# A change to a kernel

A Trainium2 kernel in raw Bass. Each change is traced through the code before it is run; then its result is given, and at the end why.

## The reference

~~~python
import numpy as np
import jax
import jax.numpy as jnp
def _softmax(x, axis=-1):
    return jax.nn.softmax(x, axis=axis)
def _gelu(x):
    return jax.nn.gelu(x, approximate=True)
def _silu(x):
    return jax.nn.silu(x)
def _sigmoid(x):
    return jax.nn.sigmoid(x)
def _layernorm(x, axis=-1, eps=1e-05):
    m = jnp.mean(x, axis=axis, keepdims=True)
    v = jnp.var(x, axis=axis, keepdims=True)
    return (x - m) / jnp.sqrt(v + eps)
def _scatter_add(tgt, idx, src, axis=0):
    return tgt.at[idx].add(src)
def _segment_sum(src, seg, n):
    return jax.ops.segment_sum(src, seg, n)
kernel_name = 'mk_adj_preln_d1_adj_r2_28c775'
def setup_inputs(seed: int=0):
    np.random.seed(seed)
    _w = jnp.asarray
    def _rec_inputs():
        import jax
        import jax.numpy as jnp
        _gk = jax.random.key(seed)
        x = -0.000929 + 1 * jax.random.normal(jax.random.fold_in(_gk, 1), (8192, 128), jnp.float32)
        _a = jax.random.bernoulli(jax.random.fold_in(_gk, 2), 0.000976562, (8192, 8192))
        _af = _a.astype(jnp.float32)
        adj = _af
        return (x, adj)
    x, adj = _rec_inputs()
    def _L0_gnn_setup():
        import jax, jax.numpy as jnp
        import numpy as np
        N, D = (4096, 128)
        EDGE_PROB = 0.005
        COS_EPS = 1e-08
        key = jax.random.key(seed)
        kx, ka = jax.random.split(key)
        x = jax.random.normal(kx, (N, D), dtype=jnp.float32)
        adj = (jax.random.uniform(ka, (N, N)) < EDGE_PROB).astype(jnp.float32)
        return {'t': jnp.float32(0.0), 'x': x, 'adj': adj, 'alpha': jnp.float32(0.5), 'beta': jnp.float32(1.0)}
    _L0_gnn_all = _L0_gnn_setup()
    _L0_gnn_in = {k: v for k, v in _L0_gnn_all.items() if k in ('t', 'alpha', 'beta')}
    del _L0_gnn_all
    return {'x': x, 'adj': adj, 'L0_gnn_t': _L0_gnn_in['t'], 'L0_gnn_alpha': _L0_gnn_in['alpha'], 'L0_gnn_beta': _L0_gnn_in['beta']}
def reference(x, adj, L0_gnn_t, L0_gnn_alpha, L0_gnn_beta):
    import jax
    import jax.numpy as jnp
    def _L0_gnn_ref(t, x, adj, alpha, beta):
        import jax, jax.numpy as jnp
        import numpy as np
        N, D = (4096, 128)
        EDGE_PROB = 0.005
        COS_EPS = 1e-08
        deg = jnp.clip(adj.sum(axis=1), 1.0)
        dis = deg ** (-0.5)
        adj_norm = dis[:, None] * adj * dis[None, :]
        diffusion = adj_norm @ x - x
        norms = jnp.maximum(jnp.linalg.norm(x, axis=-1), COS_EPS)
        sim = x @ x.T / (norms[:, None] * norms[None, :])
        attn = jax.nn.softmax(beta * sim * adj, axis=1)
        attn = jax.lax.stop_gradient(attn)
        return diffusion + jax.nn.sigmoid(alpha) * (attn @ x - x)
    h = jnp.maximum(_layernorm(x, axis=-1), 0.0)
    x = x + _L0_gnn_ref(L0_gnn_t, h, adj, L0_gnn_alpha, L0_gnn_beta)
    return x
_drawn_inputs = setup_inputs
def setup_inputs(seed=0):
    import zlib
    import numpy as np
    out = dict(_drawn_inputs(seed))
    spreads = {}
    factors = {}
    for name, (base, spread) in spreads.items():
        noise = np.random.default_rng([zlib.crc32(name.encode()), seed]).standard_normal(out[name].shape)
        drawn = base * np.exp(spread * noise) if base else spread * noise
        out[name] = jnp.asarray(drawn.astype(out[name].dtype))
    for name, factor in factors.items():
        out[name] = (out[name] * factor).astype(out[name].dtype)
    return out
~~~

## The kernel

This version passes the check below. Parts that the changes do not touch are left out, as marked.

~~~python
import numpy as np
import concourse.bass as bass
from concourse import mybir
P = 128
LN_EPS = 1e-5
COS_EPS = 1e-8
LN_SCALE = 14 * 0.6931471805599453
def gnn_block_kernel(nc, x, adj, alpha, beta, out):
    fp32 = mybir.dt.float32
    fp16 = mybir.dt.float16
    bf16 = mybir.dt.bfloat16
    fp8 = mybir.dt.float8e4
# ... lines 13 to 15 left out
    AX = mybir.AxisListType
    N = x.shape[0]
    TILES = N // P
    CH, Q, W, C, B = 4, 4, 4, 32, 4
    PT = 8
    PW = PT * P
    HALF = 512
    PANELS = TILES // PT
    UNITS = PANELS * TILES
    CHUNKS = PANELS * CH
    BLOCKS = CHUNKS * W
    GW = 16 * P
    HS = P + 2
    XS, ES = 2, 4
# ... lines 30 to 42 stand in the diff
    ADDED = (3, 4, 5)
    RUN_OF = {k: r for r, (p, k0, k1) in enumerate(RUNS) for k in range(k0, k1)}
    SUM_UNITS = [n for n in range(8, UNITS) if n % B in (0, 3) and n != 72 or n % B == 2 and 142 <= n < 182][:8 * CHUNKS]
    DONE = [[((0, 1), False), ((2, 3), True), ((4, 5), False), ((6, 7), True)],
            [((0, 1), False), ((2, 3), True), ((4, 5), True), ((6,), False), ((7,), True)]]
    STORES = [[(0, 4), (4, 8)], [(0, 4), (4, 6), (6, 8)]]
    def slot_of(n):
        return (n + sum(1 for m in AHEAD if m <= n)) % 2
    x_v = x.rearrange("(ch q w c b) d -> ch q c w (b d)", ch=CH, q=Q, w=W, c=C, b=B)
    x_again_v = x.rearrange("(p t r) d -> p r t d", t=PT, r=P)
    out_v = out.rearrange("(p t r) d -> p r t d", t=PT, r=P)
    adj_v = adj.rearrange("(p a c) j -> p c a j", a=32, c=C)
# ... lines 55 to 60 left out
    with ctx:
# ... lines 62 to 65 left out
        def sem(name):
            return ctx.enter_context(nc.semaphore(name))
        arena = sb("arena", [P, 4 * 4096], fp32)
        uT_hi = sb("uT_hi", [P, N], fp16)
# ... lines 70 to 77 left out
        ones32 = sb("ones32", [1, P], fp32)
        same_c = sb("same_c", [P, P], fp32)
        ab_row = sb("ab_row", [1, 2], fp32)
        ab = sb("ab", [P, 2], fp32)
        ebias = sb("ebias", [P, 2], fp32)
        gate = sb("gate", [P, 1], fp32)
        gate_tmp = sb("gate_tmp", [P, 2], fp32)
        neg_1_gate = sb("neg_1_gate", [P, 1], fp32)
# ... lines 86 to 88 left out
        gz = sb("gz", [P, TILES], fp32)
        mv = sb("mv", [P, TILES, 2], fp32)
        va = sb("va", [P, TILES], fp32)
        vb = sb("vb", [P, TILES], fp32)
        vc = sb("vc", [P, TILES], fp32)
        bits_bias = sb("bits_bias", [P, 1], fp32)
        rstd = sb("rstd", [P, TILES], fp32)
        shift = sb("shift", [P, TILES], fp32)
        ssq = sb("ssq", [P, TILES], fp32)
        rnorm = sb("rnorm", [P, TILES], fp32)
        cos_ps = ps("cos_ps", [P, 2, PW], fp32)
        top_ps = ps("top_ps", [P, 4, HALF], fp32)
        ab_ps = top_ps[:, 3, 0:2]
# ... lines 102 to 105 left out
        late_ps = top_ps[:, 3, 256:512]
# ... lines 107 to 109 left out
        rows8 = [arena[:, 4096 * (3 - s):4096 * (4 - s)].bitcast(fp8).rearrange("p (a l) -> p a l", l=HALF)
# ... lines 111 to 115 left out
        x_st = asb[:, :, :].rearrange("p s d -> p (s d)")[:, P:P + N].rearrange("p (s d) -> p s d", d=P)
# ... lines 117 to 133 left out
        slot8 = [s.bitcast(fp8).rearrange("p (w i b) -> p w i b", w=W, b=B) for s in slots]
        slotw = [s.bitcast(u32) for s in slots]
        SL = len(slots)
        hp = ustage[:, 0:2 * PW].rearrange("p (k t d) -> p k t d", k=2, d=P)
        o2 = ptmp[:, :].rearrange("p (k t d) -> p k t d", k=2, d=P)
        acc2 = [cos_ps[:, :, :].rearrange("p a (t k) -> p (a t) k", k=2 * P),
                top_ps[:, :, :].rearrange("p a (t k) -> p (a t) k", k=2 * P)]
        def tile_sums(panel, t):
            return acc2[0][:, 0, :] if (panel, t) == (PANELS - 1, PT - 1) else acc2[panel % 2][:, t, :]
        consts_ready = sem("consts_ready")
        ab_loaded = sem("ab_loaded")
# ... lines 145 to 152 stand in the diff
        ln_ready = sem("ln_ready")
        relu_done = sem("relu_done")
        hvar_ready = sem("hvar_ready")
        norm_root = sem("norm_root")
        rnorm_ready = sem("rnorm_ready")
# ... lines 158 to 161 left out
        u_ready = sem("u_ready")
        u1_ready = sem("u1_ready")
        uT_done = sem("uT_done")
# ... lines 165 to 168 left out
        rows_loaded = [sem(f"rows_loaded{s}") for s in range(RS)]
# ... lines 170 to 192 left out
        base_loaded = [sem(f"base_loaded{s}") for s in range(2)]
        out_ready = sem("out_ready")
        out_stored = [sem(f"out_stored{s}") for s in range(2)]
# ... lines 196 to 220 stand in the diff
            for m in range(BLOCKS):
# ... lines 222 to 229 stand in the diff
                    h_stored(half)
                    for g in range(2):
                        for q in range(Q):
                            sp.dma_start(h_again[half][C * q:C * (q + 1), 16 * g:16 * (g + 1), :].rearrange("c (w b) d -> c w (b d)", b=B),
                                         h_v[2 * half + g, q]).then_inc(h_back[half], 16)
            sp.wait_ge(rows_summed, 8 * CHUNKS)
            for w in range(W):
                sp.wait_ge(at_stored[w], 16 * CHUNKS)
            for k in range(CHUNKS):
                if k == 1:
                    sp.wait_ge(x_done, UNITS)
                elif k == 2:
                    sp.wait_ge(elo_done, UNITS)
                elif k >= 3 and k < SL:
                    sp.wait_ge(y_scaled, 8 * (k - 2))
                if k >= SL:
                    before = k - SL
                    if before % CH == CH - 1:
                        sp.wait_ge(tiles_done, PT // 2 * (before // CH + 1))
                    else:
                        sp.wait_ge(at_used, (CH - 1) * (before // CH) + before % CH + 1)
                sp.dma_start(slotw[k % SL], at_dram[ORDER.index((k // CH, k % CH))]).then_inc(at_loaded[k % SL], 16)
        @block.gpsimd
        def _(pool):
            nc.gpsimd.memset(ones32[:, :], 1.0)
            nc.gpsimd.memset(bits_bias[:, :], 0.5 * 0.6931471805599453 * (127 - 0.045))
            nc.gpsimd.memset(h1[:, :, P:HS], 1.0)
            nc.gpsimd.memset(ident32[:, :], 0.0).then_inc(consts_ready, 1)
            pool.wait_ge(consts_ready, 1)
            nc.gpsimd.affine_select(out=ident32[:, :], in_=ident32[:, :], compare_op=ALU.not_equal, fill=1.0,
                                    base=0, pattern=[[-1, P]], channel_multiplier=1).then_inc(consts_ready, 1)
            def load_rows(k, part):
                panel, ch = ORDER[k]
# ... lines 263 to 305 stand in the diff
            def var_root(g):
# ... lines 307 to 337 stand in the diff
                if run in (0, 2, 6):
                    groups = {0: 1, 2: 2, 6: CH}[run]
                    for g in range(groups):
                        act.wait_ge(h_kept[g], 16 * Q)
                    act.wait_ge(hlo_ready, 4 * groups)
                    act.wait_ge(u_ready, 2 * groups - 1)
                t0 = panel * PT
                for k, n in ((0, 3), (1, 3), (2, 2)):
# ... lines 346 to 352 stand in the diff
                    copy_acc(run)
                act.wait_ge(x_done, n + 1)
                if n >= ES:
                    act.wait_ge(attn_done, n - ES + 1)
                nc.scalar.activation(ehi[:, n % ES, :], xm[:, n % XS, :], ACT.Exp, bias=ebias[:, 0:1],
                                     scale=ab[:, 1:2]).then_inc(ehi_done, 1)
                if n >= XS:
# ... lines 360 to 375 stand in the diff
            def load_base(panel):
                act.dma_start(hp[:, panel % 2, :, :], h_again_v[panel]).then_inc(base_loaded[panel % 2], 16)
                act.dma_start(o2[:, panel % 2, :, :], x_again_v[panel]).then_inc(base_loaded[panel % 2], 16)
            act.wait_ge(dis_ready, 1)
            for g in range(FOURS):
                if g % 8 == 0:
                    act.wait_ge(h_back[g // 8], 16 * 2 * Q)
                if g >= 4:
                    act.wait_ge(y_ready, g - 3)
                for t in range(4):
                    s = g * 4 + t
                    last = nc.scalar.activation(y32[:, g % 4, t * P:(t + 1) * P], h_again[s // 32][:, s % 32, :], ACT.Copy,
                                                scale=dis2[:, s:s + 1])
                last.then_inc(y_scaled, 1)
# ... lines 390 to 393 left out
            for panel in range(PANELS):
                for part, (t0, t1) in enumerate(STORES[panel == PANELS - 1]):
                    act.wait_ge(out_ready, 2 * panel + part + 1)
# ... lines 397 to 403 left out
        def _(dve):
            chain = [0]
            def link(ins):
                chain[0] += 1
                ins.then_inc(vec_chain, 1)
                dve.wait_ge(vec_chain, chain[0])
            def refine_root(value, root, tmp, to):
                for step in range(3):
                    link(nc.vector.scalar_tensor_tensor(out=tmp, in0=value, scalar=-0.5, in1=root, op0=ALU.mult, op1=ALU.mult))
                    link(nc.vector.tensor_tensor(tmp, tmp, root, ALU.mult))
                    last = nc.vector.scalar_tensor_tensor(out=root if step < 2 else to, in0=tmp, scalar=1.5, in1=root,
                                                          op0=ALU.add, op1=ALU.mult)
                    if step < 2:
                        link(last)
                return last
            dve.wait_ge(consts_ready, 2)
            link(nc.vector.tensor_reduce(out=same_c[:, 0:C], in_=ident32[:, :].rearrange("p (q c) -> p c q", q=Q), axis=AX.X, op=ALU.add))
# ... lines 421 to 455 stand in the diff
            def square_sums(g):
                of = slice(16 * g, 16 * (g + 1))
                halves = hstats.rearrange("p s (k m) -> p s k m", m=3)
                link(nc.vector.tensor_copy(hmeans, halves[:, :, :, 1]))
                link(nc.vector.tensor_tensor(hmeans, halves[:, :, :, 1], hmeans, ALU.mult))
# ... lines 461 to 472 stand in the diff
                    link(nc.vector.tensor_copy(near, root))
                link(nc.vector.scalar_tensor_tensor(out=tmp, in0=value, scalar=-0.5, in1=near, op0=ALU.mult, op1=ALU.mult))
                link(nc.vector.tensor_tensor(tmp, tmp, near, ALU.mult))
                last = nc.vector.scalar_tensor_tensor(out=near if step < 2 else to, in0=tmp, scalar=1.5, in1=near,
                                                      op0=ALU.add, op1=ALU.mult)
                if done is None:
                    link(last)
                else:
                    last.then_inc(done, 1)
                    dve.wait_ge(done, 1)
            def late_var(g):
                of = slice(16 * g, 16 * (g + 1))
                link(mean_var(g))
                link(nc.vector.tensor_copy(late_ps[:, 0:16], mv[:, of, 1]))
                nc.vector.tensor_scalar(va[:, of], late_ps[:, 0:16], LN_EPS, None, ALU.add).then_inc(var_ready, 1)
                dve.wait_ge(var_ready, g + 1)
            def late_scale(g, step):
                of = slice(16 * g, 16 * (g + 1))
                if step == 0:
                    dve.wait_ge(std_ready, g + 1)
                late_step(va[:, of], vb[:, of], vc[:, of], rstd[:, of], step)
            def late_shift(g):
                of = slice(16 * g, 16 * (g + 1))
# ... lines 496 to 502 stand in the diff
                    dve.wait_ge(norm_root, g + 1)
                late_step(ssq[:, of], vb[:, of], vc[:, of], rnorm[:, of], step)
            def first_unit_rows():
                dve.wait_ge(rnorm_ready, 1)
                nc.vector.tensor_tensor(unit[0], x_st[:, 0:8, :], rnorm[:, 0:8].unsqueeze(2).to_broadcast([P, 8, P]),
                                        ALU.mult).then_inc(u_ready, 1)
            def late_unit_rows(hb):
                of = slice(8 * hb, 8 * (hb + 1))
                if hb > READY:
                    dve.wait_ge(uT_done, hb)
                link(nc.vector.tensor_copy(late_ps[:, 16:24], rnorm[:, of]))
                nc.vector.tensor_tensor(unit[hb], x_st[:, of, :], late_ps[:, 16:24].unsqueeze(2).to_broadcast([P, 8, P]),
                                        ALU.mult).then_inc(u_ready, 1)
                dve.wait_ge(u_ready, hb)
# ... lines 517 to 540 stand in the diff
                    dve.wait_ge(at_stored[w], 16 * k)
                nc.vector.transpose(at_words[:, w, :].rearrange("p (a r) -> p a r", r=32),
                                    rows_words[k % RS][:, :, 32 * w:32 * (w + 1)]).then_inc(at_ready, 1)
            def sum_rows(k, part):
                if part == 0:
                    dve.wait_ge(rows_loaded[k % RS], 16 * Q * (k // RS + 1))
                of = slice(64 * (k % 4) + 8 * part, 64 * (k % 4) + 8 * (part + 1))
                nc.vector.tensor_reduce(out=pairs_ps[:, of], in_=rows_pairs[k % RS][:, 8 * part:8 * (part + 1), :],
                                        axis=AX.X, op=ALU.add).then_inc(rows_summed, 1)
            def sum_bytes(batch):
# ... lines 551 to 563 left out
                for col, part in parts:
                    last = nc.vector.tensor_reduce(out=rowsums[:, col:col + 32], in_=part, axis=AX.XY, op=ALU.add)
                last.then_inc(rowsums_ready, 1)
# ... lines 567 to 570 left out
            def add_acc(run):
# ... lines 572 to 575 left out
                for k, n in ((0, 3), (1, 3), (2, 2)):
                    of = slice(t0 + 3 * k, t0 + 3 * k + n)
                    last = nc.vector.tensor_tensor(asb[:, of, 0:P + 1], top_ps[:, k, 0:n * HS].rearrange("p (t d) -> p t d", d=HS)[:, :, 0:P + 1],
                                                   asb[:, of, 0:P + 1], ALU.add)
                last.then_inc(acc_added, 1)
            def clip_deg():
                dve.wait_ge(deg_done, 1)
                for k in range(4):
                    on = slice(C * k, C * (k + 1))
                    nc.vector.tensor_scalar(degs[on, TILES:2 * TILES], deg_ps[on, :, k],
                                            1.0 / EIGHT, 1.0, ALU.mult, ALU.max).then_inc(deg_ready, 1)
# ... lines 587 to 591 left out
            def late_dis(step):
                if step == 0:
                    dve.wait_ge(deg_root, 1)
                    dve.wait_ge(deg_in_place, Q)
                late_step(degs[:, :], dis2[:, :], small[:, :], dis2[:, :], step, dis_ready if step == 2 else None)
            def masked(n):
                m = n // B
                dve.wait_ge(at_ready, m + 1)
                dve.wait_ge(cos_done, n + 1)
                if n >= XS:
# ... lines 602 to 614 stand in the diff
                masked(n)
                for run in ADDED:
                    if n == 16 * RUNS[run][2] + LAG - 1:
                        add_acc(run)
                if n % B == 1 and n // B + 1 < BLOCKS:
                    turn(n // B + 1)
                elif n in SUM_UNITS:
                    piece = SUM_UNITS.index(n)
                    sum_rows(piece // 8, piece % 8)
                if n in XSTATS:
# ... lines 625 to 645 stand in the diff
                    sum_bytes(n // TILES - 1)
                elif n % TILES == TILES - 10 and n > 2 * TILES:
                    sum_bytes(n // TILES)
# ... lines 649 to 664 left out
            for panel in range(PANELS):
# ... lines 666 to 669 left out
                for t in range(PT):
                    u = panel * PT + t
                    last = nc.vector.scalar_tensor_tensor(out=o[:, t, :], in0=asb[:, u, 0:P], scalar=gz[:, u:u + 1],
                                                          in1=o[:, t, :], op0=ALU.mult, op1=ALU.add)
                link(last)
                for tiles, store in DONE[panel == PANELS - 1]:
                    done += 1
                    dve.wait_ge(tiles_done, done)
                    for part in range(2):
                        for t in tiles:
                            last = nc.vector.scalar_tensor_tensor(out=o[:, t, :], in0=tile_sums(panel, t)[:, part * P:(part + 1) * P],
# ... lines 681 to 685 left out
                    if store:
                        last.then_inc(out_ready, 1)
        @block.tensor
        def _(pe):
            pe.wait_ge(ab_loaded, 32)
            pe.wait_ge(consts_ready, 1)
            nc.tensor.matmul(ab_ps, ones32[0:1, :], ab_row[0:1, :], start=True, stop=True).then_inc(ab_bcast, 1)
            pe.wait_ge(consts_ready, 2)
            def transposed(hb, slot):
                if hb == 1:
                    pe.wait_ge(u1_ready, 1)
# ... lines 697 to 707 left out
            def cosines(n):
# ... lines 709 to 718 left out
                for m, (mine, src) in enumerate(((uT_hi, uT_hi), (uT_hi, uT_lo), (uT_lo, uT_hi))):
                    for q in range(2):
                        last = nc.tensor.matmul(cos_ps[:, slot_of(n), q * HALF:(q + 1) * HALF].rearrange("p (w z) -> p w z", w=W),
                                                own(mine, s), columns(src, panel, q),
                                                start=(m == 0), stop=(m == 2), skip_group_check=True)
                last.then_inc(cos_done, 1)
# ... lines 725 to 731 left out
            def degrees_to_tiles():
                pe.wait_ge(place_ready, Q)
                pe.wait_ge(deg_ready, 4)
                for b in range(B):
                    last = nc.tensor.matmul(top_ps[:, 3, 256 + TILES * b:256 + TILES * (b + 1)],
                                            place[:, b].rearrange("k q c -> k (q c)"), degs[:, TILES:2 * TILES],
                                            start=(b == 0), stop=True, skip_group_check=True)
                last.then_inc(deg_moved, 1)
            def sums(n):
# ... lines 741 to 743 left out
                first, final = n == 16 * k0, n == 16 * k1 - 1
# ... lines 745 to 757 left out
                for t in range(PT):
# ... lines 759 to 761 left out
                    nc.tensor.matmul(top_ps[:, bank, col:col + P + 1], head, h1[:, s, 0:P + 1],
                                     start=(first and t % 3 == 0), stop=final, skip_group_check=True)
                    nc.tensor.matmul(top_ps[:, bank, col:col + P], head, hlo[:, s, :],
                                     start=False, stop=final, skip_group_check=True)
# ... lines 766 to 777 stand in the diff
                    if n in AHEAD:
                        pe.wait_ge(x_done, n - 1)
                        transposed(AHEAD[n], (slot_of(n) + 1) % 2)
# ... lines 781 to 783 left out
            for k in range(CHUNKS):
# ... lines 785 to 797 left out
                if ch < CH - 1:
                    for j in range(16):
                        if panel == 0 and j % 4 == 0:
                            pe.wait_ge(y_ready, 4 * ch + j // 4 + 1)
                        for t in range(PT):
                            last = one(j, t)
                    last.then_inc(at_used, 1)
                else:
                    if panel == 0:
                        pe.wait_ge(y_ready, FOURS)
                    for tiles, _ in DONE[panel == PANELS - 1]:
                        for j in range(16):
                            for t in tiles:
                                last = one(j, t)
                        last.then_inc(tiles_done, 1)
# ... lines 813 to 828 left out
~~~

## The check

Each version is built for the chip and then run in the instruction-level simulator with its race detector on. The run must end, and the outputs must be finite and agree with the reference within bounds. A version can fail by a data race, a semaphore race, a deadlock, NaN or inf, wrong values, a read of memory that it has not written, or a refusal by the build. The simulator fills memory that was never written with NaN and refuses most reads of bytes that still belong to an earlier tile.

## Change 1, to the kernel above

~~~diff
--- before.py
+++ after.py
@@ -30,13 +30,14 @@
     HB = TILES // 8
     READY = 2
     WARM = 24
+    KEPT_WARM = 9
     LAG = 3
     RS = 3
     EIGHT = 56
     PAIR = 256 * EIGHT
     FOURS = TILES // 4
     MAGIC = 1.5 * 2.0 ** 23
-    AHEAD = {23: 2, 31: 3, 67: 4, 79: 5, 99: 6, 107: 7}
+    AHEAD = {27: 2, 31: 3, 87: 4, 91: 5, 107: 6, 111: 7}
     ORDER = [(0, 0), (1, 0), (1, 1), (2, 1), (2, 0), (0, 1), (0, 2), (0, 3), (1, 2), (1, 3), (2, 2), (2, 3)]
     ORDER += [(p, ch) for p in range(3, PANELS) for ch in range(CH)]
     RUNS = [(0, 0, 1), (1, 1, 3), (2, 3, 5), (0, 5, 8), (1, 8, 10), (2, 10, 12)] + [(p, CH * p, CH * (p + 1)) for p in range(3, PANELS)]
@@ -145,8 +146,15 @@
         ab_bcast = sem("ab_bcast")
         ab_copied = sem("ab_copied")
         alpha_exp = sem("alpha_exp")
-        scalars_ready = sem("scalars_ready")
         x_loaded = [sem(f"x_loaded{g}") for g in range(CH)]
+        rows_first = sem("rows_first")
+        means_ready = sem("means_ready")
+        centred = sem("centred")
+        root_chain = sem("root_chain")
+        rstd_ready = sem("rstd_ready")
+        first_scaled = sem("first_scaled")
+        second_scaled = sem("second_scaled")
+        uT_head = sem("uT_head")
         vec_chain = sem("vec_chain")
         var_ready = sem("var_ready")
         std_ready = sem("std_ready")
@@ -196,25 +204,30 @@
         block = ctx.enter_context(nc.Block())
         @block.sync
         def _(sp):
-            sp.dma_start(ab_row[0:1, 0:1], alpha).then_inc(ab_loaded, 16)
-            sp.dma_start(ab_row[0:1, 1:2], beta).then_inc(ab_loaded, 16)
             def load_x(g, q):
                 sp.dma_start(x_st[C * q:C * (q + 1), 16 * g:16 * (g + 1), :].rearrange("c (w b) d -> c w (b d)", b=B),
                              x_v[g, q]).then_inc(x_loaded[g], 16)
             def keep_h(g):
-                sp.wait_ge(relu_done, 16 * (g + 1))
+                if g == 0:
+                    sp.wait_ge(first_scaled, 1)
+                    sp.wait_ge(second_scaled, 8)
+                else:
+                    sp.wait_ge(relu_done, 16 * g)
                 for q in range(Q):
                     sp.dma_start(h_v[g, q], x_st[C * q:C * (q + 1), 16 * g:16 * (g + 1), :].rearrange("c (w b) d -> c w (b d)", b=B)
                                  ).then_inc(h_kept[g], 16)
-            for g in range(2):
-                load_x(g, 0)
-                load_x(g, 1)
+            load_x(0, 0)
+            load_x(0, 1)
+            sp.dma_start(ab_row[0:1, 0:1], alpha).then_inc(ab_loaded, 16)
+            sp.dma_start(ab_row[0:1, 1:2], beta).then_inc(ab_loaded, 16)
+            sp.wait_ge(x_loaded[0], 16 * Q)
+            for q in range(Q):
+                load_x(1, q)
             sp.wait_ge(rows_loaded[0], 16 * Q)
             for g in range(2, CH):
                 for q in range(Q):
                     load_x(g, q)
             keep_h(0)
-            keep_h(1)
             def h_stored(half):
                 sp.wait_ge(h_kept[2 * half], 16 * Q)
                 sp.wait_ge(h_kept[2 * half + 1], 16 * Q)
@@ -222,8 +235,8 @@
                 w = m % W
                 sp.wait_ge(at_ready, m + 1)
                 sp.dma_start(at_dram[m // W, :, 1024 * w:1024 * (w + 1)], at_words[:, w, :]).then_inc(at_stored[w], 16)
-                if m in (14, 21):
-                    keep_h(2 if m == 14 else 3)
+                if m in (6, 19, 25):
+                    keep_h({6: 1, 19: 2, 25: 3}[m])
                 if m // W in (CHUNKS - 3, CHUNKS - 2) and w == W - 1:
                     half = m // W - (CHUNKS - 3)
                     sp.wait_ge(rows_summed, 8 * (m // W + 1))
@@ -263,43 +276,70 @@
                 q = part
                 pool.dma_start(rows8[k % RS][C * q:C * (q + 1), :, :],
                                adj_v[panel][:, :, 2048 * ch + 512 * q:2048 * ch + 512 * (q + 1)]).then_inc(rows_loaded[k % RS], 16)
+            def load_first_rows(half, q, signal):
+                pool.dma_start(rows8[0][C * q:C * (q + 1), :, 256 * half:256 * (half + 1)],
+                               adj_v[0][:, :, 512 * q + 256 * half:512 * q + 256 * (half + 1)]).then_inc(signal, 16)
             pool.wait_ge(x_loaded[0], 16 * Q)
-            for k in range(RS):
-                for part in range(Q):
-                    load_rows(k, part)
+            for q in range(Q):
+                load_first_rows(0, q, rows_first)
+            for q in range(Q):
+                load_first_rows(1, q, rows_loaded[0])
+            steps = [0]
+            def link(ins):
+                steps[0] += 1
+                ins.then_inc(root_chain, 1)
+                pool.wait_ge(root_chain, steps[0])
+            def first_rstd():
+                of = slice(0, 16)
+                pool.wait_ge(std_ready, 1)
+                for step in range(3):
+                    link(nc.gpsimd.tensor_tensor(vc[:, of], va[:, of], vb[:, of], ALU.mult))
+                    link(nc.gpsimd.tensor_tensor(vc[:, of], vc[:, of], vb[:, of], ALU.mult))
+                    link(nc.gpsimd.tensor_scalar(vc[:, of], vc[:, of], -0.5, 1.5, ALU.mult, ALU.add))
+                    if step < 2:
+                        link(nc.gpsimd.tensor_tensor(vb[:, of], vb[:, of], vc[:, of], ALU.mult))
+                    else:
+                        nc.gpsimd.tensor_tensor(rstd[:, of], vb[:, of], vc[:, of], ALU.mult).then_inc(rstd_ready, 1)
+            def scale_first_half():
+                pool.wait_ge(rstd_ready, 1)
+                pool.wait_ge(u_ready, 1)
+                nc.gpsimd.tensor_tensor(x_st[:, 0:8, :], x_st[:, 0:8, :], rstd[:, 0:8].unsqueeze(2).to_broadcast([P, 8, P]),
+                                        ALU.mult).then_inc(first_scaled, 1)
+            first_rstd()
+            for q in range(Q):
+                load_rows(1, q)
+            scale_first_half()
             def tail_of_h(four):
                 tiles = slice(4 * four, 4 * (four + 1))
                 pool.wait_ge(hhi_ready, four // 2 + 1)
                 nc.gpsimd.tensor_tensor(hlo[:, tiles, :], x_st[:, tiles, :], h1[:, tiles, 0:P], ALU.subtract).then_inc(hlo_ready, 1)
-            for four in range(4):
-                tail_of_h(four)
+            tail_of_h(0)
+            tail_of_h(1)
             def rest(n):
                 pool.wait_ge(ef_done, n + 1)
                 if n >= ES:
                     pool.wait_ge(attn_done, n - ES + 1)
                 nc.gpsimd.tensor_tensor(elo[:, n % ES, :], ef[:, n % XS, :], ehi[:, n % ES, :], ALU.subtract).then_inc(elo_done, 1)
             def first_unit(k):
-                return max(16 * (k - RS) + 13, SUM_UNITS[8 * (k - RS) + 7] + 1)
-            tails = {7: 4, 9: 5, 11: 6, 13: 7, 44: 8, 47: 9, 59: 10, 62: 11, 70: 12, 73: 13, 80: 14, 83: 15}
+                return 1 if k < RS else max(16 * (k - RS) + 13, SUM_UNITS[8 * (k - RS) + 7] + 1)
+            tails = {2: 2, 4: 3, 13: 4, 15: 5, 20: 6, 23: 7, 60: 8, 63: 9, 74: 10, 77: 11, 88: 12, 91: 13, 98: 14, 101: 15}
             for n in range(UNITS):
                 rest(n)
                 if n in tails:
                     tail_of_h(tails[n])
-                for k in range(RS, CHUNKS):
+                for k in range(RS - 1, CHUNKS):
                     part, odd = divmod(n - first_unit(k), 2)
                     if 0 <= part < Q and not odd:
-                        if part == 0:
+                        if part == 0 and k >= RS:
                             pool.wait_ge(rows_summed, 8 * (k - RS + 1))
                             pool.wait_ge(at_ready, W * (k - RS + 1))
                         load_rows(k, part)
         @block.scalar
         def _(act):
-            for g in range(2):
-                for q in range(2, Q):
-                    act.dma_start(x_st[C * q:C * (q + 1), 16 * g:16 * (g + 1), :].rearrange("c (w b) d -> c w (b d)", b=B),
-                                  x_v[g, q]).then_inc(x_loaded[g], 16)
-            act.wait_ge(ab_copied, 1)
-            nc.scalar.activation(gate_tmp[:, 0:1], ab[:, 0:1], ACT.Exp, scale=-1.0).then_inc(alpha_exp, 1)
+            for q in range(2, Q):
+                act.dma_start(x_st[C * q:C * (q + 1), 0:16, :].rearrange("c (w b) d -> c w (b d)", b=B), x_v[0, q]).then_inc(x_loaded[0], 16)
+            act.wait_ge(consts_ready, 1)
+            nc.scalar.activation(gz[0:1, 0:1], ones32[0:1, 0:1], ACT.Exp)
             def rough_root(root, value):
                 half = 0.5 * 0.6931471805599453
                 return nc.scalar.activation(root, value.bitcast(mybir.dt.int32), ACT.Exp, scale=-half / 2 ** 23, bias=bits_bias[:, 0:1])
@@ -307,31 +347,50 @@
                 of = slice(16 * g, 16 * (g + 1))
                 act.wait_ge(var_ready, g + 1)
                 rough_root(vb[:, of], va[:, of]).then_inc(std_ready, 1)
+            def centred_first_half():
+                act.wait_ge(means_ready, 1)
+                for s in range(8):
+                    nc.scalar.activation(x_st[:, s, :], x_st[:, s, :], ACT.Relu, bias=shift[:, s:s + 1]).then_inc(centred, 1)
+            def scale_second_half():
+                act.wait_ge(rstd_ready, 1)
+                act.wait_ge(u1_ready, 1)
+                for s in range(8, 16):
+                    nc.scalar.activation(x_st[:, s, :], x_st[:, s, :], ACT.Copy, scale=rstd[:, s:s + 1]).then_inc(second_scaled, 1)
             def relu(g, first, last):
-                act.wait_ge(ln_ready, g + 1)
+                act.wait_ge(ln_ready, g)
                 for s in range(16 * g + first, 16 * g + last):
                     nc.scalar.activation(x_st[:, s, :], x_st[:, s, :], ACT.Relu, scale=rstd[:, s:s + 1],
                                          bias=shift[:, s:s + 1]).then_inc(relu_done, 1)
             def ssq_root(g):
                 of = slice(16 * g, 16 * (g + 1))
                 act.wait_ge(hvar_ready, g + 1)
-                rough_root(vb[:, of], ssq[:, of]).then_inc(norm_root, 1)
+                rough_root(vb[:, of] if g else vb[:, 16:32], ssq[:, of]).then_inc(norm_root, 1)
             def head_of_h(hb):
-                act.wait_ge(relu_done, 8 * (hb + 1))
+                if hb == 0:
+                    act.wait_ge(first_scaled, 1)
+                elif hb == 1:
+                    act.wait_ge(second_scaled, 8)
+                else:
+                    act.wait_ge(relu_done, 8 * (hb - 1))
                 nc.scalar.activation(h1[:, 8 * hb:8 * (hb + 1), 0:P], x_st[:, 8 * hb:8 * (hb + 1), :], ACT.Copy).then_inc(hhi_ready, 1)
             def second_unit_rows():
                 act.wait_ge(rnorm_ready, 1)
                 for s in range(8, 16):
                     last = nc.scalar.activation(unit[1][:, s - 8, :], x_st[:, s, :], ACT.Copy, scale=rnorm[:, s:s + 1])
                 last.then_inc(u1_ready, 1)
+            def copy_head(hb):
+                act.wait_ge(uT_done, hb + 1)
+                nc.scalar.activation(uT_hi[:, PW * hb:PW * (hb + 1)], cos_ps[:, hb, :], ACT.Copy).then_inc(uT_head, 1)
+            centred_first_half()
             var_root(0)
-            relu(0, 0, 16)
-            var_root(1)
             ssq_root(0)
             second_unit_rows()
+            copy_head(0)
+            copy_head(1)
             head_of_h(0)
-            head_of_h(1)
-            relu(1, 0, 16)
+            act.wait_ge(ab_copied, 1)
+            nc.scalar.activation(gate_tmp[:, 0:1], ab[:, 0:1], ACT.Exp, scale=-1.0).then_inc(alpha_exp, 1)
+            scale_second_half()
             def copy_acc(run):
                 panel, _, behind = RUNS[run]
                 act.wait_ge(attn_done, 16 * behind)
@@ -346,7 +405,8 @@
                     last = nc.scalar.activation(asb[:, t0 + 3 * k:t0 + 3 * k + n, 0:P + 1],
                                                 top_ps[:, k, 0:n * HS].rearrange("p (t d) -> p t d", d=HS)[:, :, 0:P + 1], ACT.Copy)
                 last.then_inc(acc_copied, 1)
-            act.wait_ge(scalars_ready, 1)
+            RELU1 = {4: (0, 1), 5: (1, 3), 6: (3, 4), 7: (4, 5), 8: (5, 6), 9: (6, 8), 10: (8, 9), 11: (9, 10), 12: (10, 11), 13: (11, 13),
+                     14: (13, 14), 15: (14, 15), 16: (15, 16)}
             for n in range(UNITS):
                 run = RUN_OF[(n - LAG) // 16] if n >= LAG else 0
                 if n >= 16 and n - LAG + 1 == 16 * RUNS[run][2] and run not in ADDED:
@@ -360,16 +420,18 @@
                     act.wait_ge(elo_done, n - XS + 1)
                 nc.scalar.activation(ef[:, n % XS, :], xm[:, n % XS, :], ACT.Exp, bias=ebias[:, 0:1],
                                      scale=ab[:, 1:2]).then_inc(ef_done, 1)
-                if n in (3, 5, 38, 56, 64, 76):
-                    head_of_h({3: 2, 5: 3, 38: 4, 56: 5, 64: 6, 76: 7}[n])
-                elif n in (7, 55, 87):
-                    ssq_root({7: 1, 55: 2, 87: 3}[n])
-                elif n in (17, 39):
-                    var_root({17: 2, 39: 3}[n])
-                if 25 <= n < 49 and n % 3 != 0:
-                    relu(2, (n - 25) // 3 * 2 + (n - 25) % 3, (n - 25) // 3 * 2 + (n - 25) % 3 + 1)
-                elif 52 <= n < 76 and n % 3 != 0:
-                    relu(3, (n - 52) // 3 * 2 + (n - 52) % 3, (n - 52) // 3 * 2 + (n - 52) % 3 + 1)
+                if n in (1, 11, 17, 57, 71, 85, 95):
+                    head_of_h({1: 1, 11: 2, 17: 3, 57: 4, 71: 5, 85: 6, 95: 7}[n])
+                elif n in (18, 79, 99):
+                    ssq_root({18: 1, 79: 2, 99: 3}[n])
+                if n in (1, 38, 54):
+                    var_root({1: 1, 38: 2, 54: 3}[n])
+                if n in RELU1:
+                    relu(1, *RELU1[n])
+                elif 45 <= n < 69 and n % 3 != 2:
+                    relu(2, (n - 45) // 3 * 2 + (n - 45) % 3, (n - 45) // 3 * 2 + (n - 45) % 3 + 1)
+                elif 70 <= n < 94 and n % 3 != 0:
+                    relu(3, (n - 70) // 3 * 2 + (n - 70) % 3, (n - 70) // 3 * 2 + (n - 70) % 3 + 1)
                 if n == UNITS - 4:
                     act.wait_ge(deg_in_place, Q)
                     rough_root(dis2[:, :], degs[:, :]).then_inc(deg_root, 1)
@@ -421,35 +483,44 @@
             nc.vector.tensor_copy(same_c[:, C:2 * C], same_c[:, 0:C])
             link(nc.vector.tensor_copy(same_c[:, 2 * C:3 * C], same_c[:, 0:C]))
             nc.vector.tensor_copy(same_c[:, 3 * C:4 * C], same_c[:, 0:C]).then_inc(same_ready, 1)
-            dve.wait_ge(ab_bcast, 1)
-            link(nc.vector.tensor_copy(ab[:, :], ab_ps))
-            link(nc.vector.tensor_scalar(ebias[:, 1:2], ab[:, 1:2], 0.0, -1.0, ALU.max, ALU.mult))
-            nc.vector.tensor_scalar(ebias[:, 0:1], ebias[:, 1:2], LN_SCALE, None, ALU.add).then_inc(ab_copied, 1)
-            dve.wait_ge(alpha_exp, 1)
-            link(nc.vector.tensor_scalar(gate_tmp[:, 1:2], gate_tmp[:, 0:1], 1.0, None, ALU.add))
-            link(nc.vector.reciprocal(gate[:, :], gate_tmp[:, 1:2]))
-            nc.vector.tensor_scalar(neg_1_gate[:, :], gate[:, :], -1.0, -1.0, ALU.mult, ALU.add).then_inc(scalars_ready, 1)
+            def exp_scalars():
+                dve.wait_ge(ab_bcast, 1)
+                link(nc.vector.tensor_copy(ab[:, :], ab_ps))
+                link(nc.vector.tensor_scalar(ebias[:, 1:2], ab[:, 1:2], 0.0, -1.0, ALU.max, ALU.mult))
+                nc.vector.tensor_scalar(ebias[:, 0:1], ebias[:, 1:2], LN_SCALE, None, ALU.add).then_inc(ab_copied, 1)
+            def gate_scalars():
+                dve.wait_ge(alpha_exp, 1)
+                link(nc.vector.tensor_scalar(gate_tmp[:, 1:2], gate_tmp[:, 0:1], 1.0, None, ALU.add))
+                link(nc.vector.reciprocal(gate[:, :], gate_tmp[:, 1:2]))
+                link(nc.vector.tensor_scalar(neg_1_gate[:, :], gate[:, :], -1.0, -1.0, ALU.mult, ALU.add))
             def stats_of_x(g, first, last):
                 dve.wait_ge(x_loaded[g], 16 * Q)
                 for s in range(first, last):
                     ins = nc.vector.bn_stats(out=stats[:, s, :], in_=x_st[:, 16 * g + s, :])
                 link(ins)
-            def mean_var(g):
-                for s in range(16):
+            def mean_var(g, first=0, last=16):
+                for s in range(first, last):
                     ins = nc.vector.bn_aggr(out=mv[:, 16 * g + s, :], in_=stats[:, s, :])
                 return ins
-            def early_var(g):
-                of = slice(16 * g, 16 * (g + 1))
-                link(mean_var(g))
-                nc.vector.tensor_scalar(va[:, of], mv[:, of, 1], LN_EPS, None, ALU.add).then_inc(var_ready, 1)
-            def early_shift(g):
-                of = slice(16 * g, 16 * (g + 1))
-                dve.wait_ge(std_ready, g + 1)
-                link(refine_root(va[:, of], vb[:, of], vc[:, of], rstd[:, of]))
-                nc.vector.scalar_tensor_tensor(out=shift[:, of], in0=mv[:, of, 0], scalar=-1.0, in1=rstd[:, of],
-                                               op0=ALU.mult, op1=ALU.mult).then_inc(ln_ready, 1)
+            def first_means(half):
+                of = slice(8 * half, 8 * (half + 1))
+                link(mean_var(0, 8 * half, 8 * (half + 1)))
+                minus = nc.vector.tensor_scalar(shift[:, of], mv[:, of, 0], -1.0, None, ALU.mult)
+                if half == 0:
+                    minus.then_inc(means_ready, 1)
+                else:
+                    link(minus)
+            def first_var():
+                nc.vector.tensor_scalar(va[:, 0:16], mv[:, 0:16, 1], LN_EPS, None, ALU.add).then_inc(var_ready, 1)
+            def centred_second_half():
+                for s in range(8, 16):
+                    last = nc.vector.tensor_scalar(x_st[:, s, :], x_st[:, s, :], shift[:, s:s + 1], 0.0, ALU.add, ALU.max)
+                link(last)
             def stats_of_h(g, first, last):
-                dve.wait_ge(relu_done, 16 * g + last)
+                if g:
+                    dve.wait_ge(relu_done, 16 * (g - 1) + last)
+                elif first == 0:
+                    dve.wait_ge(centred, last)
                 for s in range(first, last):
                     ins = nc.vector.bn_stats(out=hstats[:, s, :], in_=x_st[:, 16 * g + s, :])
                 link(ins)
@@ -461,12 +532,18 @@
                 link(nc.vector.scalar_tensor_tensor(out=hmeans, in0=hmeans, scalar=P / 2.0, in1=halves[:, :, :, 2],
                                                     op0=ALU.mult, op1=ALU.add))
                 link(nc.vector.tensor_reduce(out=late_ps[:, 0:16], in_=hmeans, axis=AX.X, op=ALU.add))
-                nc.vector.tensor_scalar(ssq[:, of], late_ps[:, 0:16], COS_EPS * COS_EPS, None, ALU.max).then_inc(hvar_ready, 1)
+                if g:
+                    last = nc.vector.tensor_scalar(ssq[:, of], late_ps[:, 0:16], COS_EPS * COS_EPS, None, ALU.max)
+                else:
+                    dve.wait_ge(var_ready, 1)
+                    last = nc.vector.scalar_tensor_tensor(out=ssq[:, of], in0=va[:, of], scalar=COS_EPS * COS_EPS, in1=late_ps[:, 0:16],
+                                                          op0=ALU.mult, op1=ALU.max)
+                last.then_inc(hvar_ready, 1)
                 dve.wait_ge(hvar_ready, g + 1)
-            def early_norms(g):
-                of = slice(16 * g, 16 * (g + 1))
-                dve.wait_ge(norm_root, g + 1)
-                refine_root(ssq[:, of], vb[:, of], vc[:, of], rnorm[:, of]).then_inc(rnorm_ready, 1)
+            def first_norms():
+                of, apart = slice(0, 16), slice(16, 32)
+                dve.wait_ge(norm_root, 1)
+                refine_root(ssq[:, of], vb[:, apart], vc[:, apart], rnorm[:, of]).then_inc(rnorm_ready, 1)
             def late_step(value, root, tmp, to, step, done=None):
                 near = late_ps[:, 0:value.shape[-1]]
                 if step == 0:
@@ -496,7 +573,7 @@
                 link(nc.vector.tensor_copy(late_ps[:, 0:16], rstd[:, of]))
                 nc.vector.scalar_tensor_tensor(out=shift[:, of], in0=mv[:, of, 0], scalar=-1.0, in1=late_ps[:, 0:16],
                                                op0=ALU.mult, op1=ALU.mult).then_inc(ln_ready, 1)
-                dve.wait_ge(ln_ready, g + 1)
+                dve.wait_ge(ln_ready, g)
             def late_norms(g, step):
                 of = slice(16 * g, 16 * (g + 1))
                 if step == 0:
@@ -517,24 +594,31 @@
             def copy_uT(hb, slot):
                 dve.wait_ge(uT_done, hb + 1)
                 of = slice(PW * hb, PW * (hb + 1))
-                link(nc.vector.tensor_copy(uT_hi[:, of], cos_ps[:, slot, :]))
+                if hb < READY:
+                    dve.wait_ge(uT_head, hb + 1)
+                else:
+                    link(nc.vector.tensor_copy(uT_hi[:, of], cos_ps[:, slot, :]))
                 nc.vector.tensor_tensor(uT_lo[:, of], cos_ps[:, slot, :], uT_hi[:, of], ALU.subtract).then_inc(uT_copied, 1)
-            stats_of_x(0, 0, 16)
-            early_var(0)
-            early_shift(0)
-            stats_of_x(1, 0, 16)
-            early_var(1)
-            for four in range(4):
-                stats_of_h(0, 4 * four, 4 * (four + 1))
+            for half in range(2):
+                stats_of_x(0, 8 * half, 8 * (half + 1))
+                first_means(half)
+            first_var()
+            centred_second_half()
+            for half in range(2):
+                stats_of_h(0, 8 * half, 8 * (half + 1))
             square_sums(0)
-            early_norms(0)
+            first_norms()
             first_unit_rows()
-            early_shift(1)
+            exp_scalars()
+            stats_of_x(1, 0, 8)
             copy_uT(0, 0)
+            stats_of_x(1, 8, 11)
             copy_uT(1, 1)
             def turn(m):
                 k, w = m // W, m % W
-                if w == 0:
+                if m == 0:
+                    dve.wait_ge(rows_first, 16 * Q)
+                elif m == 2 or k and w == 0:
                     dve.wait_ge(rows_loaded[k % RS], 16 * Q * (k // RS + 1))
                 if m >= W:
                     dve.wait_ge(x_done, B * (m - W + 1))
@@ -602,13 +686,15 @@
                     dve.wait_ge(ef_done, n - XS + 1)
                 nc.vector.tensor_tensor(xm[:, n % XS, :], cos_ps[:, slot_of(n), :], at8[:, m % W, :, n % B], ALU.mult).then_inc(x_done, 1)
             turn(0)
-            XSTATS = {6: (2, 0, 4), 7: (2, 4, 9), 8: (2, 9, 10), 9: (2, 10, 11), 11: (2, 11, 12), 12: (2, 12, 13), 13: (2, 13, 14),
-                      14: (2, 14, 16), 24: (3, 0, 1), 25: (3, 1, 2), 27: (3, 2, 3), 28: (3, 3, 4), 29: (3, 4, 5), 30: (3, 5, 6),
-                      32: (3, 6, 7), 33: (3, 7, 8), 34: (3, 8, 13), 35: (3, 13, 14), 36: (3, 14, 15), 37: (3, 15, 16)}
-            HSTATS = {0: (1, 0, 4), 2: (1, 4, 8), 3: (1, 8, 12), 4: (1, 12, 16),
-                      46: (2, 0, 5), 47: (2, 5, 6), 48: (2, 6, 7), 49: (2, 7, 8), 50: (2, 8, 13), 51: (2, 13, 14), 52: (2, 14, 15), 53: (2, 15, 16),
-                      75: (3, 0, 1), 76: (3, 1, 2), 77: (3, 2, 3), 80: (3, 3, 4), 81: (3, 4, 5), 82: (3, 5, 10),
-                      83: (3, 10, 11), 84: (3, 11, 12), 85: (3, 12, 14), 86: (3, 14, 16)}
+            XSTATS = {0: (1, 11, 16),
+                      20: (2, 0, 1), 21: (2, 1, 2), 24: (2, 2, 3), 25: (2, 3, 4), 28: (2, 4, 5), 29: (2, 5, 6), 32: (2, 6, 7), 33: (2, 7, 8),
+                      34: (2, 8, 13), 35: (2, 13, 14), 36: (2, 14, 15), 37: (2, 15, 16),
+                      46: (3, 0, 5), 47: (3, 5, 6), 48: (3, 6, 7), 49: (3, 7, 8), 50: (3, 8, 13), 51: (3, 13, 14), 52: (3, 14, 15), 53: (3, 15, 16)}
+            HSTATS = {8: (1, 0, 1), 9: (1, 1, 2), 10: (1, 2, 6), 11: (1, 6, 7), 12: (1, 7, 8), 13: (1, 8, 9), 14: (1, 9, 11), 15: (1, 11, 12),
+                      16: (1, 12, 13), 17: (1, 13, 14), 18: (1, 14, 16),
+                      62: (2, 0, 5), 66: (2, 5, 10), 67: (2, 10, 11), 68: (2, 11, 12), 69: (2, 12, 13), 71: (2, 13, 14), 72: (2, 14, 15),
+                      73: (2, 15, 16), 84: (3, 0, 1), 85: (3, 1, 2), 88: (3, 2, 3), 89: (3, 3, 4), 92: (3, 4, 5), 93: (3, 5, 6), 94: (3, 6, 11),
+                      95: (3, 11, 12), 96: (3, 12, 13), 97: (3, 13, 14), 98: (3, 14, 16)}
             for n in range(UNITS):
                 if n in AHEAD:
                     copy_uT(AHEAD[n], (slot_of(n) + 1) % 2)
@@ -625,21 +711,26 @@
                     stats_of_x(*XSTATS[n])
                 if n in HSTATS:
                     stats_of_h(*HSTATS[n])
-                if n in (15, 38):
-                    late_var(2 if n == 15 else 3)
-                elif n in (19, 20, 21, 41, 42, 43):
-                    late_scale(2 if n < 30 else 3, (n - 19) % 22)
-                elif n in (22, 45):
-                    late_shift(2 if n == 22 else 3)
-                elif n in (6, 54, 86):
-                    square_sums({6: 1, 54: 2, 86: 3}[n])
-                elif n in (10, 58, 90):
+                if n in (2, 38, 54):
+                    late_var({2: 1, 38: 2, 54: 3}[n])
+                elif n in (3, 42, 58):
                     for step in range(2):
-                        late_norms({10: 1, 58: 2, 90: 3}[n], step)
-                elif n in (14, 61, 93):
-                    late_norms({14: 1, 61: 2, 93: 3}[n], 2)
-                elif n in (18, 26, 62, 70, 94, 102):
-                    late_unit_rows({18: 2, 26: 3, 62: 4, 70: 5, 94: 6, 102: 7}[n])
+                        late_scale({3: 1, 42: 2, 58: 3}[n], step)
+                elif n in (4, 43, 59):
+                    late_scale({4: 1, 43: 2, 59: 3}[n], 2)
+                elif n in (5, 44, 60):
+                    late_shift({5: 1, 44: 2, 60: 3}[n])
+                elif n in (18, 78, 98):
+                    square_sums({18: 1, 78: 2, 98: 3}[n])
+                elif n in (22, 82, 102):
+                    for step in range(2):
+                        late_norms({22: 1, 82: 2, 102: 3}[n], step)
+                elif n in (23, 83, 103):
+                    late_norms({23: 1, 83: 2, 103: 3}[n], 2)
+                elif n in (26, 30, 86, 90, 106, 110):
+                    late_unit_rows({26: 2, 30: 3, 86: 4, 90: 5, 106: 6, 110: 7}[n])
+                elif n == 6:
+                    gate_scalars()
                 elif n == 186:
                     make_place()
                 if n in (74, 138):
@@ -766,12 +857,12 @@
                     last = nc.tensor.matmul(top_ps[:, bank, col:col + P + 1], tail, h1[:, s, 0:P + 1],
                                             start=False, stop=final, skip_group_check=True)
                 last.then_inc(attn_done, 1)
-            pe.wait_ge(relu_done, 16)
+            pe.wait_ge(centred, 8)
             for k in range(WARM):
                 nc.tensor.matmul(cos_ps[:, 0, 0:P], ident32[:, :], ident32[:, :], start=True, stop=True)
             transposed(0, 0)
             transposed(1, 1)
-            for k in range(WARM):
+            for k in range(KEPT_WARM):
                 nc.tensor.matmul(top_ps[:, 0, 0:P], ident32[:, :], ident32[:, :], start=True, stop=True)
             for n in range(UNITS + LAG):
                 if n < UNITS:
~~~

### Trace

1. Hunks in order.
- Constants: `KEPT_WARM = 9`; `AHEAD` moves transposes 2..7 to units 27, 31, 87, 91, 107, 111, changing `slot_of`.
- Semaphores: `scalars_ready` goes; `rows_first`, `means_ready`, `centred`, `root_chain`, `rstd_ready`, `first_scaled`, `second_scaled`, `uT_head` come.
- SP: load order; `keep_h` waits, at m = 6, 19, 25.
- Pool: rows 0 in two halves, `first_rstd`, `scale_first_half`, chunk 2 loaded inside the loop, new `tails`.
- ACT: early Exp into `gz[0:1, 0:1]`, centring of tiles 0-7, scaling of tiles 8-15, `copy_head`, `RELU1`, new unit numbers.
- DVE: `exp_scalars` and `gate_scalars` moved; centred statistics; `first_norms` on `vb`/`vc` columns 16:32; `ln_ready` shifted by one; `copy_uT`; `turn` waits; new unit tables.
- PE: waits `centred` 8; nine kept warm matmuls on `top_ps` bank 0.

2. Algebra of group 0. `x_st` holds c = relu(x-m), later multiplied by rstd > 0, so h is unchanged. The floor on ‖h‖² becomes COS_EPS²·(var+eps) on ‖c‖², which is `va * COS_EPS * COS_EPS` max `late_ps[:, 0:16]`. One input is SBUF and one PSUM, so it is legal for VectorE. Pool forms vb·(1.5-0.5·va·vb²), the same Newton step. The values agree.

3. Does a tile of group 0 get rewritten too early? Tiles 0-7: DVE's `bn_stats` is linked before `means_ready`; ACT centres and raises `centred` to 8; `stats_of_h(0, 0, 8)` waits 8. `first_unit_rows` reads them and raises `u_ready`; Pool waits `u_ready` 1 before scaling. Tiles 8-15: DVE centres, linked; ACT reads them after `rnorm_ready`, then scales behind `u1_ready` 1. `head_of_h(0)` waits `first_scaled`, and `keep_h(0)` waits `first_scaled` 1 and `second_scaled` 8. Closed.

4. `vb`: Pool works on columns 0:16 while DVE uses 16:32. ACT's `ssq_root(0)` writes 16:32 behind `hvar_ready` 1. `var_root(1)` rewrites 16:32 at unit 1, after `x_done` 2, which follows `first_norms` on DVE. `late_scale(1, 0)` waits `std_ready` 2. Pool's chain waits after each link, which also covers the Trainium skill's warning about consecutive Pool instructions. Closed.

5. Rows 0. First halves write bytes 0:256 of each 512 from columns 512q..512q+255. `turn` takes words 32w:32(w+1), so w = 0, 1 stay within bytes 0:256 and need only `rows_first` 64. `turn(2)` waits `rows_loaded[0]` 64; `sum_rows(0, 0)` waits the same. Chunk 1 is loaded before the loop. Chunk 2 is loaded at units 1, 3, 5, 7, and `turn(8)` at unit 29 waits for it. Chunk 3 starts at max(13, 23+1) = 24, behind `rows_summed` 8 and `at_ready` 4. The count of `rows_loaded[0]` goes 64, then 128. Closed.

6. Can the start-up block? ACT: centring needs `means_ready`; `ssq_root(0)` needs DVE; `copy_head(0)` needs `uT_done` 1 from PE, which needs `centred` 8 and the unit rows. DVE reaches `exp_scalars` first, needing `ab_bcast`, which PE gives before anything else. `copy_uT(0, 0)` waits `uT_head` 1, from ACT. ACT's `ab_copied` comes from DVE before `copy_uT`. Pool's `tail_of_h(0)` needs `hhi_ready` 1, before ACT's loop. There is no cycle.

7. `copy_head` and `copy_uT` read the same banks of `cos_ps`. DVE reads slot 0 only after `uT_head` 1 while ACT may read slot 1, whose banks differ (1024 fp32 = 2 banks per slot). `uT_copied` follows both. Closed.

8. Loop, group 1. `XSTATS[0]` ends the statistics; `late_var(1)` at DVE unit 2 gives `var_ready` 2. ACT waits for it in unit 1 after `ef_done` 2; `masked(2)` needs only `ef_done` 1. `late_shift(1)` at unit 5 gives `ln_ready` 1; ACT waits in unit 4 after `ef_done` 5, while `masked(5)` needs 4. `HSTATS` at 10 needs `relu_done` 6, reached at ACT unit 8; at 14 it needs 11, reached at 12; at 18 it needs 16, reached at 16. `head_of_h(2)` at 11 needs 8, and `RELU1[9]` has given 10-1 = 9-equivalent at least.

9. Correction to step 8: `RELU1[9] = (8, 9)` gives exactly 9 once unit 9 ends (`RELU1[8]` is (5, 6), printed `9: (6, 8)`), so after unit 9 the count is 8 and after unit 10 it is 9. The need of 8 is met either way.

10. Groups 2 and 3. `late_shift` at 44 and 60 gives `ln_ready` 2, 3; `relu(2)` runs 45..67 and `relu(3)` 70..92, each 16 tiles. `HSTATS` 66 needs ten tiles of group 2, done at 58; 94 needs eleven of group 3, done at 85. Heads at 57, 71, 85, 95 need 24, 32, 40, 48, all reached. `keep_h` at m = 6, 19, 25 follows turns at units 21, 73, 97, with counts 16, 32, 48 met. `late_ps[:, 0:16]` has no visible user between units 3-4, 42-43, 22-23, 82-83 or 102-103.

11. `AHEAD`. At 27, `slot_of` is 0, so the transpose uses slot 1; unit 25 used slot 1 and `x_done` ≥ 26 covers it. Unit rows are made at 26, 30, 86, 90, 106, 110, one unit earlier each. Tiles 16.. are first needed at unit 32, tiles 24.. at 40, 32.. at 96, 40.. at 104, 48.. at 112, 56.. at 120; all transposes precede. Closed.

12. Tails. Pool's tiles 8-11 and 12-15 come at units 2 and 4, whereas all four came before the loop. `sums(8)` runs at PE step 11. The wait inside `sums` is in left-out lines; a wait by tile is harmless and a wait for four at `sums(0)` would block. The deciding line is left out, so nothing is concluded.

13. Removed block: DVE used to wait `ab_bcast` at its start. Now `square_sums(0)` writes `late_ps`, `top_ps[:, 3, 256:512]`, before `exp_scalars` waits. PE writes `ab_ps`, `top_ps[:, 3, 0:2]`, in the same bank. Does anything order them? Besides its own `vec_chain`, DVE's earlier waits are `consts_ready`, `x_loaded[0]`, `centred`; none comes from PE. By semaphores the bank is unguarded, and the Trainium skill's PSUM page asks for a guard by bank. The bytes are disjoint. In time, the PE matmul needs two tiny DMAs queued just behind two x loads, while DVE must first have the whole of x group 0 and then run 16 `bn_stats`, 16 `bn_aggr`, 8 centring operations and 16 more `bn_stats`. A same-time collision is remote. A byte-level detector finds nothing; a bank-level ordering one would object.

14. `gz[0:1, 0:1]` is written by ACT from `ones32`, whose memset precedes `consts_ready` 1 on Pool; later ACT increments order it before DVE's use. `neg_1_gate` and `gate` are linked on DVE at unit 6, behind `alpha_exp`. ACT reads `ab` and `ebias` behind `ab_copied`.

15. Weighing. Counts and waits close everywhere printed. The riskiest new access of data is Pool's in-place scaling of tiles 0-7, closed by `pool.wait_ge(u_ready, 1)`. The remaining doubt is bank 3 in step 13, possible only under a bank-level ordering rule, and after it the unseen wait of step 12. A pass is the more likely forecast.

Verdict before the run: it passes the check (chance of passing: 62 in 100).

### Result

The version failed with a data race.

~~~text
PsumBankConflict: PSUM bank conflict (core 0): DVE WRITE(top_ps) and the earlier PE WRITE(top_ps) both use PSUM bank 7, partitions 0-31, and nothing orders them: the earlier instruction is PE instruction #1 and engine DVE is only synchronized with PE instructions through #0.
Prior Instruction I-8973 :  PE Matmult wait:S[consts_ready]>=1 out=[dt.float32@top_ps_set+1536:[[2048, 128], [1, 2]]] in=[dt.float32@ab_row_set:[[2, 1], [1, 2]], dt.float32@ones32_set:[[128, 1], [1, 128]]] start_tensor_calc=True stop_tensor_calc=True tile_size=(32, 128) tile_position=(0, 0)  update:S[ab_bcast]++1
Current Instruction I-5194 : DVE BNStats wait:S[centred]>=8 out=[dt.float32@top_ps_set+1856:[[2048, 128], [1, 6]]] in=[dt.float32@asb_set+128:[[8320, 128], [1, 128]]] 
~~~

## Trying a fix

Step 13 found it: PE instruction #1 writes `ab_ps`, at `top_ps_set+1536`, bank 7. DVE meets that bank even before `square_sums(0)`, with the `bn_stats` of `stats_of_h(0, 0, 8)` at +1856. DVE must wait for `ab_bcast` 1 before that loop; `exp_scalars` can stay late.

~~~diff
--- before.py
+++ after.py
@@ -605,4 +605,5 @@
             first_var()
             centred_second_half()
+            dve.wait_ge(ab_bcast, 1)
             for half in range(2):
                 stats_of_h(0, 8 * half, 8 * (half + 1))
~~~

The wait puts the `ab_ps` matmul before every DVE write to that bank, `square_sums(0)` included. It cannot block: the matmul needs only `ab_loaded` 32 and `consts_ready` 1, and neither depends on DVE. No count changes. The remaining risk is a fault that the early stop hid, chiefly the left-out wait of `sums` against the tails now made at units 2 and 4. A pass remains more likely. Chance of passing: 77 in 100.

The patched version passed the check.

The pass confirms that waiting for `ab_bcast` 1 ahead of `stats_of_h(0, 0, 8)` removes the reported fault, and that no other fault was hidden behind it in this check; the patched version was not run on a chip. The line cures the fault. It adds one order: DVE's statistics of the centred tiles can no longer start before the `ab_ps` matmul has finished. `exp_scalars()` stays late, where its own wait is now redundant.

## Why change 1 failed

The deciding rule is one of banks, not bytes: the Trainium skill's PSUM page asks for a guard by bank × quadrant, and the check's message applies the same rule to disjoint columns. Before change 1, `dve.wait_ge(ab_bcast, 1)` stood ahead of all DVE statistics and protected these lines; the change moved it into `exp_scalars()`, called after `first_unit_rows()`.

On a chip nothing orders the pair in the failing version either. If the two writes coincide, the same page gives `PSUM_COLLISION` and a mostly dropped VectorE write. How often the timing would allow that was not run.

The trace in hindsight. Step 13 found the moved wait, the PE writer and the bank, then went wrong twice. It took `square_sums(0)` as DVE's first access to the bank; the first is `bn_stats(out=hstats[:, s, :]` in `stats_of_h`, whose place in `top_ps` is in left-out lines. The printed `late_ps = top_ps[:, 3, 256:512]` was still enough to predict the conflict.

It then dismissed the pair by time ("a same-time collision is remote") and by "A byte-level detector finds nothing". The stated check lists a data race without limiting it to bytes, and the guard by bank that step 13 itself cites covers this pair, so a bank-level rule was at hand. DMA issue order orders no completion of `ab_loaded` against `x_loaded[0]`. Step 15's "Counts and waits close everywhere printed" is false by step 13's own finding, and it treated a certain missing order as a residual doubt.

Step 8's "9-equivalent" is meaningless, and step 9 opens with a false `RELU1[9] = (8, 9)`. The entry is `(6, 8)`, so `relu_done` is 8 after unit 9 and 9 after unit 10. The conclusion stands.

To carry over. When a wait on another engine is moved later in a queue, list every access that now comes before it to a PSUM bank × quadrant which that engine also accesses, disjoint columns included. Close each such pair by a semaphore chain, never by an estimate of time.
